# A change to a kernel

A Trainium2 kernel in raw Bass. Each change is traced through the code before it is run; then its result is given, and at the end why.

## The inputs

From the reference program:

~~~python
kernel_name = 'mk_xattn_ffn_d2_seqx_r4_e7d21c'
~~~

The reference program's inputs, by name, type and shape:

~~~text
x: float32 [4, 1024, 256]
ctx_1024: float32 [4, 154, 256]
mask_Bx1x1xS2_ik0: int32 [4, 1, 1, 154]
L0_xattn_W: float32 [256, 512]
L0_xattn_b: float32 [256]
L0_ffn_Wg: float32 [8, 256]
L0_ffn_W1: float32 [8, 512, 256]
L0_ffn_W2: float32 [8, 256, 512]
L0_ffn_W3: float32 [8, 512, 256]
L1_xattn_W_out: float32 [256, 256]
L1_ffn_w_gate: float32 [768, 256]
L1_ffn_w_up: float32 [768, 256]
L1_ffn_w_down: float32 [256, 768]
~~~

## The kernel

This version passes the check below. Parts that the changes do not touch are left out, as marked.

~~~python
from contextlib import ExitStack
import numpy as np
import concourse.bass as bass
from concourse import mybir
F32 = mybir.dt.float32
F32R = mybir.dt.float32r
BF16 = mybir.dt.bfloat16
I32 = mybir.dt.int32
U32 = mybir.dt.uint32
I16 = mybir.dt.int16
U16 = mybir.dt.uint16
ALU = mybir.AluOpType
ACT = mybir.ActivationFunctionType
AX = mybir.AxisListType
P = 128
B, L, D = 4, 1024, 256
N = B * L
NT = N // P
BT = L // P
DC = D // P
S2 = 154
SR = S2 - P
E, CAP, H = 8, 512, 512
# ... lines 24 to 27 left out
HEADS, HD = 16, 16
HI = 768
HIC = HI // P
DIGITS = 15
QB = 32
EPS = 1e-5
STEP = 4
NS = NT // STEP
C_ID, C_BLK, C_TRI = 0, P, 2 * P
# ... lines 37 to 42 left out
C_ONE = C_TILE + 2 * P
# ... lines 44 to 65 left out
class Chain:
    def __init__(self, eng, sem):
        self.eng, self.sem, self.n = eng, sem, 0
    def step(self, ins):
        ins.then_inc(self.sem, 1)
        self.n += 1
    def wait(self):
        self.eng.wait_ge(self.sem, self.n)
    def link(self, ins):
        self.step(ins)
        self.wait()
# ... lines 77 to 109 left out
def norm_variance(dve, ch, stats, mean, var, tmp):
    ch.link(dve.tensor_tensor(mean, stats[:, :, 1], stats[:, :, 4], ALU.add))
    ch.step(dve.tensor_scalar(mean, mean, 0.5, None, ALU.mult))
    ch.step(dve.tensor_tensor(tmp, stats[:, :, 1], stats[:, :, 4], ALU.subtract))
    ch.link(dve.tensor_tensor(var, stats[:, :, 2], stats[:, :, 5], ALU.add))
    ch.step(dve.tensor_scalar(var, var, 1.0 / D, EPS, ALU.mult, ALU.add))
    ch.link(dve.tensor_tensor(tmp, tmp, tmp, ALU.mult))
    ch.link(dve.scalar_tensor_tensor(var, tmp, 0.25, var, ALU.mult, ALU.add))
def norm_rstd(dve, ch, root, var, rstd, tmp):
    ch.link(dve.reciprocal(rstd, root))
    ch.link(dve.tensor_tensor(tmp, rstd, rstd, ALU.mult))
    ch.link(dve.tensor_tensor(tmp, tmp, var, ALU.mult))
    ch.link(dve.tensor_scalar(tmp, tmp, -0.5, 1.5, ALU.mult, ALU.add))
    ch.link(dve.tensor_tensor(rstd, rstd, tmp, ALU.mult))
def build(nc, a, out):
    with ExitStack() as ctx:
        def sem(name):
            return ctx.enter_context(nc.semaphore(name))
        def sb(stack, name, shape, dt=F32):
            return stack.enter_context(nc.sbuf_tensor(name, shape, dt))
        bank = [ctx.enter_context(nc.psum_tensor(f"bank{i}", [P, 1024], F32)) for i in range(4)]
        x3_dram = nc.dram_tensor("x3_dram", (N, D), F32, kind="Internal").ap()
        x2_dram = nc.dram_tensor("x2_dram", (N, D), F32, kind="Internal").ap()
        row_dram = nc.dram_tensor("row_dram", (N, ROW), F32, kind="Internal").ap()
        def tiles(dram):
            return dram.rearrange("(t p) d -> p t d", p=P)
# ... lines 136 to 145 left out
        ident = cst[:, C_ID:C_ID + P]
        ones = cst[:, C_ONE:C_ONE + P]
        x1 = sb(ctx, "x1", [P, NT, D])
        stats = sb(ctx, "stats", [P, NT, 6])
        mean = sb(ctx, "mean", [P, NT])
        rstd = sb(ctx, "rstd", [P, NT])
        var = sb(ctx, "var", [P, NT])
        root = sb(ctx, "root", [P, NT])
        tmp = sb(ctx, "tmp", [P, NT])
        idx = sb(ctx, "idx", [P, E, CT], U32)
        wupT = sb(ctx, "wupT", [P, DC, HI])
        wgateT = sb(ctx, "wgateT", [P, DC, HI])
        wdownT = sb(ctx, "wdownT", [P, HIC, D])
# ... lines 159 to 163 left out
        xr = sb(resid, "xr", [P, NT, D])
# ... lines 165 to 171 left out
        with ExitStack() as st:
            wx2T = sb(st, "wx2T", [P, DC, D])
            b_bc = sb(st, "b_bc", [P, D])
            ctx_lo = sb(st, "ctx_lo", [P, B, D])
            ctx_hi = sb(st, "ctx_hi", [SR, B, D])
# ... lines 177 to 183 left out
                def _(sp):
                    sp.dma_start(cst[:], a["cst"]).then_inc(cst_in, 16)
                    for b in range(B):
                        sp.dma_start(xr[:, b * BT:(b + 1) * BT, :],
                                     tiles(a["x"])[:, b * BT:(b + 1) * BT, :]).then_inc(x_in[b], 16)
                @block.scalar
                def _(act):
                    act.dma_start(ctx_lo[:], a["ctx"][:, 0:P, :].rearrange("b s d -> s b d")).then_inc(ctx_in, 16)
                    act.dma_start(ctx_hi[:], a["ctx"][:, P:S2, :].rearrange("b s d -> s b d")).then_inc(ctx_in, 16)
                    act.dma_start(wx2T[:], a["wx2T"].rearrange("(c p) e -> p c e", p=P)).then_inc(wx_in, 16)
                    act.dma_start(b_bc[:], a["b"].rearrange("(o d) -> o d", o=1).broadcast_to([P, D])).then_inc(wx_in, 16)
                    act.dma_start(wx1T[:], a["wx1T"].rearrange("(c p) e -> p c e", p=P)).then_inc(wx_in, 16)
                    act.dma_start(wgT[:], a["wgT"].rearrange("(c p) e -> p c e", p=P)).then_inc(wx_in, 16)
                    act.wait_ge(x_stat, NT + 1)
                    act.activation(root[:], var[:], ACT.Sqrt).then_inc(x_root, 1)
                    act.wait_ge(wx_in, 64)
# ... lines 200 to 241 left out
        with nc.Block() as block:
# ... lines 243 to 266 left out
            def _(pe):
                pe.sem_inc(b_t, 2)
                def turned(s, i):
                    pe.wait_ge(b_xn, s * STEP + STEP)
                    pe.wait_ge(b_xnT, s + 1)
                    for k in range(STEP):
                        for c in range(DC):
                            mm = pe.transpose(bank[i][:, (k * DC + c) * P:(k * DC + c + 1) * P],
                                              xn[i][:, k, c * P:(c + 1) * P], ident)
                    mm.then_inc(b_t, 1)
# ... lines 277 to 286 left out
            def _(act):
                act.sem_inc(b_xnT, 2)
                def copied(s, i):
                    act.wait_ge(b_t, s + 3)
                    act.copy(xnT[i][:].rearrange("p k c t -> p (k c t)"), bank[i][:, :]).then_inc(b_xnT, 1)
                act.preload_act_table(ACT.Sqrt)
                paired(act, NS, copied)
                act.wait_ge(b_var, 1)
                act.activation(root[:], var[:], ACT.Sqrt).then_inc(b_root, 1)
            @block.gpsimd
            def _(pool):
                for s in range(NS):
                    t = slice(s * STEP, (s + 1) * STEP)
                    b = s * STEP // BT
                    pool.tensor_tensor(x1[:, t, :], xr[:, t, :], bias[:, b:b + 1, :].broadcast_to([P, STEP, D]),
                                       ALU.add).then_inc(b_pre, 1)
        c_xn, c_t, c_xnT, c_mm, c_sc = (sem(n) for n in ("c_xn", "c_t", "c_xnT", "c_mm", "c_sc"))
        c_row = [sem(f"c_row{i}") for i in range(2)]
        with nc.Block() as block:
# ... lines 306 to 320 left out
            def _(sp):
                for i in range(2):
                    sp.sem_inc(c_row[i], 16)
                def written(s, i):
                    sp.wait_ge(c_xn, s * STEP + STEP)
                    sp.dma_start(tiles(row_dram)[:, bass.ds(s * STEP, STEP), 0:D], xn[i][:]).then_inc(c_row[i], 16)
                paired(sp, NS, written)
                for i in range(2):
                    sp.wait_ge(c_row[i], 16 + 16 * (NS // 2))
            @block.tensor
            def _(pe):
                pe.sem_inc(c_t, 2)
                def turned(s, i):
                    pe.wait_ge(c_xn, s * STEP + STEP)
                    pe.wait_ge(c_xnT, s + 1)
                    for k in range(STEP):
                        for c in range(DC):
                            mm = pe.transpose(bank[i][:, (k * DC + c) * P:(k * DC + c + 1) * P],
                                              xn[i][:, k, c * P:(c + 1) * P], ident)
                    mm.then_inc(c_t, 1)
# ... lines 341 to 350 left out
            def _(act):
                act.sem_inc(c_xnT, 2)
                def copied(s, i):
                    act.wait_ge(c_t, s + 3)
                    act.copy(xnT[i][:].rearrange("p k c t -> p (k c t)"), bank[i][:, :]).then_inc(c_xnT, 1)
                act.preload_act_table(ACT.Exp)
                paired(act, NS, copied)
        with ExitStack() as st:
# ... lines 359 to 379 left out
            wT = sb(st, "wT", [P, NT, E])
            idx32 = sb(st, "idx32", [32, E, 16], U32)
            sgn, cnt0, want, cnt, rowmax, negmax, star, need, sume, rsum = (small[:, i:i + 1] for i in range(10))
            d_dve, d_cnt, d_pe, d_act, d_bits, d_out = (sem(n) for n in ("d_dve", "d_cnt", "d_pe", "d_act", "d_bits", "d_out"))
            d_tot, d_wt, d_idx, d_x1 = sem("d_tot"), sem("d_wt"), sem("d_idx"), sem("d_x1")
# ... lines 385 to 387 left out
            with nc.Block() as block:
                @block.sync
                def _(sp):
                    sp.dma_start(digits[:], a["digits"]).then_inc(d_bits, 16)
                    for b in range(B):
                        t = slice(b * BT, (b + 1) * BT)
                        sp.dma_start(tiles(x2_dram)[:, t, :], x1[:, t, :]).then_inc(d_x1, 16)
                    sp.wait_ge(d_wt, 1)
                    sp.dma_start(tiles(row_dram)[:, :, D:ROW], wT[:]).then_inc(d_out, 16)
# ... lines 397 to 400 left out
                    sp.wait_ge(d_x1, 16 * B)
                @block.vector
                def _(dve):
# ... lines 404 to 473 left out
                    dve.engine_nop().then_inc(d_cnt, 1)
# ... lines 475 to 484 left out
                def _(act):
                    act.wait_ge(d_dve, 12)
                    act.activation(v[:], sg[:], ACT.Exp, bias=negmax).then_inc(d_act, 1)
                @block.tensor
                def _(pe):
# ... lines 490 to 503 left out
                    pe.transpose(bank[2][0:1, 0:P], rowmax, ident).then_inc(d_pe, 1)
                    pe.wait_ge(d_cnt, CB + 3)
                    pe.matmul(bank[2][:, 512:512 + E], ones[0:1, :], emax[:], start=True, stop=True).then_inc(d_pe, 1)
# ... lines 507 to 517 left out
                            for j in range(SEG):
                                n = (k * E + e) * SEG + j
                                mm = pe.matmul(bank[3][0:32, 512 + e * 32:512 + (e + 1) * 32], hot_hi[:, n, :],
                                               hot_lo[:, n, :, :].rearrange("p n l -> p (n l)"),
                                               start=(k + j == 0), stop=(k == 1 and j == SEG - 1))
# ... lines 523 to 531 stand in the diff
            wmax = sb(st, "wmax", [P, NW // QB])
            winv = sb(st, "winv", [P, NW // QB])
            w1 = [sb(st, f"w1_{i}", [P, DC, H]) for i in range(2)]
            w3 = [sb(st, f"w3_{i}", [P, DC, H]) for i in range(2)]
            w2 = [sb(st, f"w2_{i}", [P, HC, D]) for i in range(2)]
# ... lines 537 to 542 left out
            e_idx, e_xT, e_xc, e_h, e_gate, e_hT, e_y, e_yw, e_put = (
                sem(n) for n in ("e_idx", "e_xT", "e_xc", "e_h", "e_gate", "e_hT", "e_y", "e_yw", "e_put"))
            e_free = sem("e_free")
            e_go = sem("e_go")
            e_got = [sem(f"e_got{i}") for i in range(2)]
            e_w = [sem(f"e_w{i}") for i in range(2)]
            with nc.Block() as block:
                @block.sync
                def _(sp):
                    def weights(e, i):
                        sp.wait_ge(e_y, e + 1)
                        sp.dma_start(w1[i][:], a["w1T"][bass.ds(e, 1)].rearrange("o (c p) h -> p (o c) h", p=P)).then_inc(e_w[i], 16)
                        sp.dma_start(w3[i][:], a["w3T"][bass.ds(e, 1)].rearrange("o (c p) h -> p (o c) h", p=P)).then_inc(e_w[i], 16)
                        sp.dma_start(w2[i][:], a["w2T"][bass.ds(e, 1)].rearrange("o (c p) d -> p (o c) d", p=P)).then_inc(e_w[i], 16)
                    paired(sp, E, weights)
# ... lines 558 to 610 left out
                def _(act):
                    act.sem_inc(e_xc, 1)
                    def copied(e, i):
                        act.wait_ge(e_xT, e + 3)
                        act.copy(xgT[i][:].rearrange("p c t -> p (c t)"), bank[0][:, :]).then_inc(e_xc, 1)
# ... lines 616 to 623 left out
                    at = 0
# ... lines 625 to 632 left out
                def _(pe):
                    pe.sem_inc(e_xT, 2)
                    pe.sem_inc(e_y, 2)
                    def turned(e, i):
                        pe.wait_ge(e_got[i], e * (8 * CT) + (16 * CT - 8 * CT * i))
                        pe.wait_ge(e_xc, e + 1)
                        for c in range(DC):
                            for k in range(CT):
                                mm = pe.transpose(bank[0][:, c * CAP + k * P:c * CAP + (k + 1) * P],
                                                  xg[i][:, k, c * P:(c + 1) * P], ident)
                        mm.then_inc(e_xT, 1)
                    def ffn(e, i, more):
# ... lines 645 to 653 left out
                        if more:
                            turned(e + 1, 1 - i)
# ... lines 656 to 658 left out
                            for c in range(HC):
                                mm = pe.matmul(bank[3][:, k * D:(k + 1) * D], hT[:, c, k * P:(k + 1) * P], w2[i][:, c, :],
                                               start=(c == 0), stop=(c == HC - 1))
                        mm.then_inc(e_y, 1)
# ... lines 663 to 716 stand in the diff
            G, GH = 4, 4
            RR = GH * SR
            SW = 64
            PR = HEADS // 2
# ... lines 721 to 727 stand in the diff
            sc_lo, sc_rr = sb(st, "sc_lo", [P, B]), sb(st, "sc_rr", [RR, B])
            bi_lo, bi_rr, bi_hi = sb(st, "bi_lo", [P, B]), sb(st, "bi_rr", [RR, B]), sb(st, "bi_hi", [SR, B])
            anyv = sb(st, "anyv", [P, B])
            kx = [sb(st, f"kx{n}", [n, HEADS, SW], F32R) for n in (P, SR)]
            kxb = [sb(st, f"kxb{n}", [n, HEADS, MW], BF16) for n in (P, SR)]
            K = [sb(st, f"K{i}", [P, PR, 2, P], F32R) for i in range(2)]
            Kr = [sb(st, f"Kr{i}", [P, PR, RR], F32R) for i in range(2)]
            Kb = [sb(st, f"Kb{i}", [P, G, GH, S2], BF16) for i in range(2)]
            V = [sb(st, f"V{i}", [P, PR, 2, 2 * HD]) for i in range(2)]
            Vr = [sb(st, f"Vr{i}", [RR, G, GH, HD]) for i in range(2)]
# ... lines 738 to 757 stand in the diff
            units = G * (GH + 1)
            NKX, NKE = 12, 12
# ... lines 760 to 808 stand in the diff
                    for b in range(2):
                        bb = i * 2 + b
                        for r in range(2):
                            s = bb * 2 + r
# ... lines 813 to 815 left out
            with nc.Block() as block:
                @block.sync
                def _(sp):
                    def tails(b, i, at):
                        sp.wait_ge(g_done, b + 1)
                        for h in range(GH):
                            sp.dma_start(Vr[i][h * SR:(h + 1) * SR, :, h, :],
                                         a["ctx"][bass.ds(at, 1), P:S2, :].rearrange("o s (g h d) -> (o s) g h d", g=G, h=GH)[:, :, h, :]
                                         ).then_inc(g_vr[i], 16)
                    blocks(sp, lambda: tails(0, 0, 0), tails, lambda s, b, r, nx: None)
                    sp.wait_ge(g_vr[0], 16 * GH * 3)
                    sp.wait_ge(g_vr[1], 16 * GH * 2)
                @block.gpsimd
                def _(pool):
                    def keys(b, i, at):
                        pool.wait_ge(g_kt, b + 1)
                        pool.wait_ge(g_done, b + 1)
                        pool.sem_inc(g_go, 1)
                        for n, (c, bi) in enumerate(((ctx_lo, bi_lo), (ctx_hi, bi_hi))):
                            k = c[:, bass.ds(at, 1), :].rearrange("p o (h d) -> p (o h) d", d=HD)
                            pool.tensor_copy(kx[n][:, :, 0:HD], k).then_inc(g_kx, 1)
                            pool.tensor_copy(kx[n][:, :, HD:2 * HD], k).then_inc(g_kx, 1)
                            pool.tensor_copy(kxb[n][:, :, 0:HD], k).then_inc(g_kx, 1)
                            pool.tensor_copy(kxb[n][:, :, HD:HD + 1], bi[:, bass.ds(at, 1)].unsqueeze(1).broadcast_to([bi.shape[0], HEADS, 1])).then_inc(g_kx, 1)
                            pool.wait_ge(g_kx, b * NKX + n * 5 + 1)
                            pool.sem_inc(g_go, 1)
                            pool.tensor_tensor(kx[n][:, :, 2 * HD:3 * HD], k, kx[n][:, :, 0:HD].bitcast(F32), ALU.subtract).then_inc(g_kx, 1)
                        for h in range(2):
                            pool.tensor_copy(V[i][:, :, h, h * HD:(h + 1) * HD],
                                             ctx_lo[:, bass.ds(at, 1), :].rearrange("p o (n h d) -> p (o n) h d", h=2, d=HD)[:, :, h, :]).then_inc(g_kx, 1)
# ... lines 846 to 856 stand in the diff
                    def body(s, b, r, nx):
                        pool.wait_ge(g_tf, s * QT + QT)
                        split(s + 1)
                    blocks(pool, first, keys, body)
                @block.vector
                def _(dve):
                    def keys(b, i, at):
                        for n, col in enumerate((sc_lo, bi_lo, sc_rr, bi_rr)):
                            rows = P if n < 2 else RR
                            dve.wait_ge(g_done, b + 1)
                            dve.tensor_copy(mcol[i][0:rows, n:n + 1], col[:, bass.ds(at, 1)]).then_inc(g_mc, 1)
                        dve.wait_ge(g_kt, b + 2)
                        for t, src in enumerate((TB, MX)):
                            src = src[:].rearrange("p (n s) -> p n s", n=4)
                            for h in range(2):
                                rows = slice(h * SW, (h + 1) * SW)
                                dve.tensor_copy(K[i][rows, 4 * t:4 * t + 4, h, :], src[rows, :, 0:P]).then_inc(g_K, 1)
                                for o in range(2):
                                    at_ = (o * 2 + h) * SR
                                    dve.tensor_copy(Kr[i][rows, :, :].rearrange("p (t n o) r -> p t n o r", t=2, o=2)[:, t, :, o, at_:at_ + SR],
                                                    src[rows, :, :].rearrange("p (n o) s -> p n o s", o=2)[:, :, o, P:S2]).then_inc(g_K, 1)
# ... lines 878 to 884 stand in the diff
                                                  mean[:, bass.ds(t, 1)], rstd[:, bass.ds(t, 1)], ALU.subtract, ALU.mult).then_inc(done, 1)
                    def maximum(n, m):
                        dve.wait_ge(g_mx, n * 16 + m + 1)
                        k, g = m // G, m % G
# ... lines 889 to 897 stand in the diff
                        dve.reciprocal(d, d).then_inc(g_n, 1)
                        dve.wait_ge(g_n, s * 16 + h * 8 + k * 2 + 2)
                        dve.tensor_tensor(attT[h][:, k * P:(k + 1) * P], o, d, ALU.mult).then_inc(g_n, 1)
                    def first():
                        dve.sem_inc(g_red, 2)
# ... lines 903 to 916 stand in the diff
                        queries(n, nx)
                        for m in range(16):
                            maximum(n, m)
                            if m >= 8 and m % 2 == 0:
# ... lines 921 to 927 stand in the diff
                        dve.wait_ge(g_x3, s + 2)
                        for k in range(QT):
                            dve.bn_stats(stats[:, s * QT + k, :], xr[:, s * QT + k, :]).then_inc(g_st, 1)
                    blocks(dve, first, keys, body)
                @block.scalar
                def _(act):
                    act.preload_act_table(ACT.Exp)
                    def cast(n):
                        act.wait_ge(g_tb, n + 1)
                        act.copy(qTb[:].rearrange("p k g t -> p (k g t)"), TB[:].bitcast(BF16)).then_inc(g_qTb, 1)
                    def keys(b, i, at):
                        act.wait_ge(g_kt, b + 2)
                        act.wait_ge(g_done, b + 1)
                        for h in range(GH):
                            rows = slice(h * MW, (h + 1) * MW)
                            act.copy(Kb[i][rows, :, h, :], SP_[rows, 0:G * S2 // 2].bitcast(BF16).rearrange("p (g s) -> p g s", g=G)).then_inc(g_Kb, 1)
# ... lines 944 to 952 stand in the diff
                        act.sem_inc(g_p, 2)
                        act.sem_inc(g_ob, 1)
                        keys(0, 0, 0)
                        cast(0)
                        turned(0)
                    def body(s, b, r, nx):
                        if r == 0:
                            act.wait_ge(g_mc, s * 2 + 4)
                        for n in range(units):
                            h = n % (GH + 1)
                            act.wait_ge(g_s, s * units + n + 1)
                            act.wait_ge(g_pv, s * units + n + 1)
                            rows, at = (P, 0) if h < GH else (RR, 2)
                            act.activation(pr[n % 2][0:rows, :], SP_[0:rows, (n % 2) * half:(n % 2 + 1) * half], ACT.Exp,
                                           bias=mcol[b][0:rows, at + 1:at + 2], scale=mcol[b][0:rows, at:at + 1]).then_inc(g_p, 1)
# ... lines 968 to 975 left out
                def _(pe):
                    def keys(b, i, at):
                        pe.wait_ge(g_kx, b * NKX + NKX)
                        for n in range(PR):
                            dst = (TB, MX)[n // 4][:].bitcast(F32R)[:, (n % 4) * 256:(n % 4) * 256 + S2]
# ... lines 981 to 983 left out
                        for g in range(G):
                            dst = SP_[:, g * S2 // 2:(g + 1) * S2 // 2].bitcast(BF16)
                            four = [t[:, g * GH:(g + 1) * GH, :].rearrange("p h w -> p (h w)") for t in kxb]
                            pe.transpose(dst[:, 0:P], four[0], identb[:])
                            mm = pe.transpose(dst[:, P:S2], four[1], identb[0:SR, 0:SR])
                        mm.then_inc(g_kt, 1)
                    def turn_bf16(n):
                        pe.wait_ge(g_qb, n * QT + QT)
                        for k in range(QT):
                            for g in range(G):
                                mm = pe.transpose(TB[:].bitcast(BF16)[:, (k * G + g) * P:(k * G + g + 1) * P],
                                                  qb[:, k, g * GH:(g + 1) * GH, :].rearrange("p h w -> p (h w)"), identb[:])
                        mm.then_inc(g_tb, 1)
                    def maximum(n, i, m):
                        k, g = m // G, m % G
                        if m == 0:
                            pe.wait_ge(g_qTb, n + 1)
                        pe.wait_ge(g_red, n * 16 + m + 1)
                        for u in range(2):
                            mm = pe.matmul((MX, TB)[m % 2][:, u * half:u * half + 2 * S2], qTb[:, k, g, :],
                                           Kb[i][:, g, u * 2:u * 2 + 2, :].rearrange("p h s -> p (h s)"), start=True, stop=True)
                        mm.then_inc(g_mx, 1)
                    def turn(n):
                        pe.wait_ge(g_qx, n * 3 + 4)
# ... lines 1008 to 1014 stand in the diff
                            mm.then_inc(g_tf, 1)
                    def first():
                        pe.sem_inc(g_kt, 1)
                        pe.sem_inc(g_done, 2)
                        pe.sem_inc(g_pv, 2)
# ... lines 1020 to 1026 left out
                    def body(s, b, r, nx):
                        def score(n):
                            g, h = n // (GH + 1), n % (GH + 1)
                            pe.wait_ge(g_p, s * units + n + 1)
                            dst = SP_[:, (n % 2) * half:(n % 2 + 1) * half]
                            if h < GH:
                                at = g * GH + ORDER[h]
                                mm = pe.matmul(dst, K[b][:, at // 2, at % 2, :], qT[:, at // 2, :, :].rearrange("p k t -> p (k t)"),
                                               start=True, stop=True)
                            else:
                                for o in range(2):
                                    mm = pe.matmul(dst[0:RR, :], Kr[b][:, 2 * g + o, :], qT[:, 2 * g + o, :, :].rearrange("p k t -> p (k t)"),
                                                   start=(o == 0), stop=(o == 1))
                            mm.then_inc(g_s, 1)
                        def values(n):
                            g, h = n // (GH + 1), n % (GH + 1)
                            pe.wait_ge(g_p, s * units + n + 3)
                            if n == 0:
                                pe.wait_ge(g_x3, s + 1)
                            if n % (units // 2) == 0:
                                pe.wait_ge(g_ob, s * 2 + n // (units // 2) + 1)
                            if h < GH:
                                at = g * GH + ORDER[h]
                                rows = slice(at % 8 // 2 * 32, at % 8 // 2 * 32 + 32)
                                for o, w in enumerate((V[b][:, at // 2, at % 2, :], ones2[:, at % 2, :])):
                                    mm = pe.matmul(OO[rows, o * half:(o + 1) * half], w, pr[n % 2][:, :], start=(at % 2 == 0), stop=False,
                                                   skip_group_check=True)
                            else:
                                rows = slice(g % 2 * 64, g % 2 * 64 + 64)
                                for o, w in enumerate((Vr[b][:, g, :, :].rearrange("r h d -> r (h d)"), tailones[:])):
# ... lines 1057 to 1064 stand in the diff
                            pe.wait_ge(g_Kb, s * 2 + 6)
                        score(0)
                        for n in range(units):
                            if n == TURN_AT:
                                if r == 1:
# ... lines 1070 to 1077 left out
                        for k in range(QT):
                            pe.wait_ge(g_n, s * 16 + k * 2 + 11)
                            for c in range(DC):
                                mm = pe.matmul(OO[:, k * D:(k + 1) * D], attT[c][:, k * P:(k + 1) * P], woT[:, c, :],
                                               start=(c == 0), stop=(c == DC - 1))
                        mm.then_inc(g_pj, 1)
# ... lines 1084 to 1091 stand in the diff
        MAGIC = 1.5 * 2.0 ** 23
        xqT = x1[:].rearrange("p t d -> p (t d)").rearrange("p (c t) -> p c t", c=DC)
        with ExitStack() as st:
            xn = sb(st, "hxn", [P, NT, D])
            xq = [sb(st, f"xq{i}", [P, STEP, D]) for i in range(2)]
            h_x3, h_dve, h_var, h_root, h_xn, h_am, h_pe, h_xq, h_t, h_xqT = (
                sem("h_" + n) for n in "x3 dve var root xn am pe xq t xqT".split())
            with nc.Block() as block:
                @block.sync
                def _(sp):
                    for b in range(B):
                        t = slice(b * BT, (b + 1) * BT)
                        sp.dma_start(tiles(x3_dram)[:, t, :], xr[:, t, :]).then_inc(h_x3, 16)
                    sp.wait_ge(h_x3, 16 * B)
                @block.vector
                def _(dve):
                    ch = Chain(dve, h_dve)
                    norm_variance(dve, ch, stats, mean[:], var[:], tmp[:])
                    dve.engine_nop().then_inc(h_var, 1)
                    dve.wait_ge(h_root, 1)
                    norm_rstd(dve, ch, root[:], var[:], rstd[:], tmp[:])
                    def largest(s, i):
                        for k in range(STEP):
                            t = s * STEP + k
                            dve.tensor_scalar(xn[:, t, :], xr[:, t, :], mean[:, bass.ds(t, 1)], rstd[:, bass.ds(t, 1)],
                                              ALU.subtract, ALU.mult).then_inc(h_xn, 1)
# ... lines 1118 to 1131 left out
                def _(act):
                    act.preload_act_table(ACT.Sqrt)
                    act.wait_ge(h_var, 1)
                    act.activation(root[:], var[:], ACT.Sqrt).then_inc(h_root, 1)
                    act.sem_inc(h_xqT, 2)
                    def rounded(s, i):
                        act.wait_ge(h_t, s + 3)
                        act.activation(xqT[:, :, bass.ds(s * STEP * P, STEP * P)], bank[i][:].rearrange("p (c t) -> p c t", c=DC),
                                       ACT.Copy, bias=-MAGIC).then_inc(h_xqT, 1)
                    paired(act, NS, rounded)
                @block.tensor
                def _(pe):
                    spread_max(pe, h_dve, h_pe, 13)
                    pe.sem_inc(h_t, 2)
                    def turned(s, i):
                        pe.wait_ge(h_xq, s + 1)
                        pe.wait_ge(h_xqT, s + 1)
                        for k in range(STEP):
                            for c in range(DC):
                                mm = pe.transpose(bank[i][:, (c * STEP + k) * P:(c * STEP + k + 1) * P],
                                                  xq[i][:, k, c * P:(c + 1) * P], ident)
                        mm.then_inc(h_t, 1)
                    paired(pe, NS, turned)
# ... lines 1155 to 1163 left out
        u_mm, u_f, u_am, u_dve, u_pe, u_q = (sem("u_" + n) for n in "mm f am dve pe q".split())
        with nc.Block() as block:
# ... lines 1166 to 1197 left out
            def _(dve):
# ... lines 1199 to 1203 left out
                def scaled(base, turned, at):
                    dve.wait_ge(u_am, base + NC)
                    global_max(dve, ch, NC, u_pe, turned)
                    dve.wait_ge(u_pe, turned + 2)
# ... lines 1208 to 1221 left out
        with ExitStack() as st:
# ... lines 1223 to 1228 left out
            k_gq, k_sg, k_sq, k_g, k_am, k_dve, k_pe, k_go = (sem("k_" + n) for n in "gq sg sq g am dve pe go".split())
# ... lines 1230 to 1306 left out
                def _(pe):
                    spread_max(pe, k_dve, k_pe, 1)
                    spread_max(pe, k_dve, k_pe, 1 + 1 + 5 + 1)
        upst.close()
        with ExitStack() as st:
            OW = HIC * TB_
            xtmp = x1[:].rearrange("p t d -> p (t d)")
            oi = [xtmp[:, i * OW // 2:(i + 1) * OW // 2].bitcast(I16).rearrange("p (c t) -> p c t", c=HIC) for i in range(2)]
            x3, y = ([xtmp[:, OW + (2 * n + i) * STEP * D:OW + (2 * n + i + 1) * STEP * D].rearrange("p (k d) -> p k d", k=STEP)
# ... lines 1316 to 1355 left out
                def _(act):
                    def integers(s, i):
                        act.wait_ge(m_l, s + 1)
                        act.sem_inc(m_go, 1)
                        act.activation(oi[i], fb[:, :, bass.ds(s * TB_, TB_)], ACT.Copy, scale=qs[:, 9:10]).then_inc(m_i, 1)
                        act.wait_ge(m_i, s + 1)
                        act.wait_ge(m_mm, s + 1)
                        act.copy(oh[i][:], oi[i]).then_inc(m_h, 1)
                    paired(act, NB_, integers)
# ... lines 1365 to 1383 left out
def kernel(x, ctx_1024, mask_Bx1x1xS2_ik0, L0_xattn_W, L0_xattn_b, L0_ffn_Wg, L0_ffn_W1, L0_ffn_W2, L0_ffn_W3,
# ... lines 1385 to 1387 left out
    def turned(w):
        return np.ascontiguousarray(np.swapaxes(np.asarray(w), -1, -2))
# ... lines 1390 to 1409 left out
~~~

## The check

Each version is built for the chip and then run in the instruction-level simulator with its race detector on. The run must end, and the outputs must be finite and agree with the reference within bounds. A version can fail by a data race, a semaphore race, a deadlock, NaN or inf, wrong values, a read of memory that it has not written, or a refusal by the build. The simulator fills memory that was never written with NaN and refuses most reads of bytes that still belong to an earlier tile. The race detector takes semaphore waits and drains, with what follows from them, as order. Queue order serves between TensorE's matmuls and transposes, except in the row-tile case below; on another engine it does not order a compute instruction's write after an earlier compute instruction's read, whatever the distance. It also counts as data races, when nothing orders them, two engines on one PSUM bank and 32-partition quadrant, reads included; two matmuls from different row tiles of one tiling mode into one bank and quadrant; and two Pool instructions in which different Q7 cores both read or both write the same 16 partitions, the cores being counted from each operand's start partition. A wait on an engine's compute instruction covers its earlier compute instructions. Most reads of SBUF or PSUM bytes last written under another tensor's name are refused, padding included.

## Change 1, to the kernel above

~~~diff
--- before.py
+++ after.py
@@ -523,9 +523,8 @@
                     mm.then_inc(d_pe, 1)
         l0.close()
         NW = 2 * HIC * D + DC * HI
-        quant = ctx.enter_context(ExitStack())
-        wn = sb(quant, "wn", [P, NW])
-        wblk = wn[:].rearrange("p (n q) -> p n q", q=QB)
+        wn = x1[:].rearrange("p t d -> p (t d)")[:, 0:NW]
+        wblk = wn.rearrange("p (n q) -> p n q", q=QB)
         f_w, f_dve = sem("f_w"), sem("f_dve")
         with ExitStack() as st:
             wi = sb(st, "wi", [P, NW], I16)
@@ -663,54 +662,6 @@
                     turned(0, 0)
                     chained(pe, E, ffn)
         with ExitStack() as st:
-            f_in = [sem(f"f_in{b}") for b in range(B)]
-            f_norm, f_st, f_root, f_var, f_cp, f_wt = (sem(n) for n in ("f_norm", "f_st", "f_root", "f_var", "f_cp", "f_wt"))
-            with nc.Block() as block:
-                @block.sync
-                def _(sp):
-                    for b in range(B):
-                        t = slice(b * BT, (b + 1) * BT)
-                        sp.dma_start(xr[:, t, :], tiles(x2_dram)[:, t, :]).then_inc(f_in[b], 16)
-                @block.scalar
-                def _(act):
-                    for i, wT in enumerate((wupT, wgateT)):
-                        for c in range(DC):
-                            act.wait_ge(f_wt, i * DC + c + 1)
-                            act.copy(wT[:, c, :], bank[i * DC + c][:, 0:HI]).then_inc(f_cp, 1)
-                    for g in range(2):
-                        act.wait_ge(f_wt, 2 * DC + g + 1)
-                        act.copy(wdownT[:, g * 3:g * 3 + 3, :], bank[g][:, 0:3 * D].rearrange("p (c d) -> p c d", c=3)).then_inc(f_cp, 1)
-                    act.wait_ge(f_var, 1)
-                    act.activation(root[:], var[:], ACT.Sqrt).then_inc(f_root, 1)
-                @block.vector
-                def _(dve):
-                    ch = Chain(dve, f_norm)
-                    for b in range(B):
-                        dve.wait_ge(f_in[b], 16)
-                        for t in range(b * BT, (b + 1) * BT):
-                            dve.bn_stats(stats[:, t, :], xr[:, t, :]).then_inc(f_st, 1)
-                    dve.wait_ge(f_st, NT)
-                    norm_variance(dve, ch, stats, mean[:], var[:], tmp[:])
-                    dve.engine_nop().then_inc(f_var, 1)
-                    dve.wait_ge(f_root, 1)
-                    norm_rstd(dve, ch, root[:], var[:], rstd[:], tmp[:])
-                @block.tensor
-                def _(pe):
-                    for i in range(2):
-                        for c in range(DC):
-                            for n in range(HIC):
-                                w = wn[:, i * HIC * D + n * D + c * P:i * HIC * D + n * D + (c + 1) * P]
-                                mm = pe.transpose(bank[i * DC + c][:, n * P:(n + 1) * P], w, ident)
-                            mm.then_inc(f_wt, 1)
-                    pe.wait_ge(f_cp, 2 * DC)
-                    for g in range(2):
-                        for c in range(3):
-                            for n in range(DC):
-                                at = 2 * HIC * D + n * HI + (g * 3 + c) * P
-                                mm = pe.transpose(bank[g][:, c * D + n * P:c * D + (n + 1) * P], wn[:, at:at + P], ident)
-                        mm.then_inc(f_wt, 1)
-        quant.close()
-        with ExitStack() as st:
             QT = 4
             QN = QT * P
             NQ = N // QN
@@ -721,7 +672,14 @@
             MROW = 3 * HD
             MW = 32
             woT = sb(st, "woT", [P, DC, D])
-            ctx_lo = sb(st, "actx_lo", [P, B, D])
+            free = x1[:].rearrange("p t d -> p (t d)")
+            def place(at, n):
+                return free[:, at * QN:(at + n) * QN]
+            pr = [place(i, 1) for i in range(2)]
+            ob = [place(2 + 2 * i, 2) for i in range(2)]
+            attT = [place(6 + i, 1) for i in range(2)]
+            q = place(8, 2).rearrange("p (t h d) -> p t h d", t=QT, h=HEADS)
+            ctx_lo = place(10, 2).rearrange("p (b d) -> p b d", b=B)
             ctx_hi = sb(st, "actx_hi", [SR, B, D])
             mk_lo, mk_rr, mk_hi = sb(st, "mk_lo", [P, B], I32), sb(st, "mk_rr", [RR, B], I32), sb(st, "mk_hi", [SR, B], I32)
             va_lo, va_rr, va_hi = sb(st, "va_lo", [P, B]), sb(st, "va_rr", [RR, B]), sb(st, "va_hi", [SR, B])
@@ -738,20 +696,16 @@
             mcol = [sb(st, f"mcol{i}", [P, 4]) for i in range(2)]
             ones2 = sb(st, "ones2", [P, 2, 2 * HD])
             tailones = sb(st, "tailones", [RR, GH * HD])
-            q = sb(st, "q", [P, QT, HEADS, HD])
             qb = sb(st, "qb", [P, QT, HEADS, MW], BF16)
             qx = sb(st, "qx", [P, QT, HEADS, SW], F32R)
             qTb = sb(st, "qTb", [P, QT, G, P], BF16)
             qT = sb(st, "qT", [P, PR, QT, P], F32R)
-            pr = [sb(st, f"pr{i}", [P, QN]) for i in range(2)]
-            ob = [sb(st, f"ob{i}", [P, 2 * QN]) for i in range(2)]
-            attT = [sb(st, f"attT{i}", [P, QN]) for i in range(2)]
             identb = sb(st, "identb", [P, P], BF16)
             identr = sb(st, "identr", [P, P], F32R)
             g_in, g_dve, g_mk, g_any, g_pool, g_set = (sem(n) for n in ("g_in", "g_dve", "g_mk", "g_any", "g_pool", "g_set"))
-            (g_q, g_qb, g_qx, g_tb, g_qTb, g_mx, g_red, g_tf, g_qTa, g_qTd, g_s, g_p, g_pv, g_n, g_pj, g_x3, g_kx, g_kt,
+            (g_q, g_qb, g_qx, g_tb, g_qTb, g_mx, g_red, g_tf, g_qTa, g_s, g_p, g_pv, g_n, g_pj, g_x3, g_kx, g_kt,
              g_K, g_Kb, g_mc, g_done, g_go, g_ob, g_st) = (sem("g_" + n) for n in (
-                "q qb qx tb qTb mx red tf qTa qTd s p pv n pj x3 kx kt K Kb mc done go ob st".split()))
+                "q qb qx tb qTb mx red tf qTa s p pv n pj x3 kx kt K Kb mc done go ob st".split()))
             g_vr = [sem(f"g_vr{i}") for i in range(2)]
             TB, MX, SP_, OO = bank
             half = 512
@@ -760,49 +714,88 @@
             ORDER = (0, 2, 1, 3)
             TURN_AT = 2
             MAX_AT = 4
+            f_in = [sem(f"f_in{b}") for b in range(B)]
+            f_norm, f_st, f_root, f_var, f_cp, f_wt = (sem(n) for n in ("f_norm", "f_st", "f_root", "f_var", "f_cp", "f_wt"))
             with nc.Block() as block:
                 @block.sync
                 def _(sp):
-                    sp.dma_start(ctx_lo[:], a["ctx"][:, 0:P, :].rearrange("b s d -> s b d")).then_inc(g_in, 16)
-                    sp.dma_start(ctx_hi[:], a["ctx"][:, P:S2, :].rearrange("b s d -> s b d")).then_inc(g_in, 16)
-                    sp.dma_start(woT[:], a["woT"].rearrange("(c p) e -> p c e", p=P)).then_inc(g_in, 16)
-                    sp.dma_start(tailones[:], a["tail"]).then_inc(g_in, 16)
-                    sp.dma_start(mk_lo[:], a["maskT"][0:P, :]).then_inc(g_mk, 16)
-                    sp.dma_start(mk_hi[:], a["maskT"][P:S2, :]).then_inc(g_mk, 16)
+                    for b in range(B):
+                        t = slice(b * BT, (b + 1) * BT)
+                        sp.dma_start(xr[:, t, :], tiles(x2_dram)[:, t, :]).then_inc(f_in[b], 16)
+                @block.scalar
+                def _(act):
+                    act.dma_start(ctx_lo, a["ctx"][:, 0:P, :].rearrange("b s d -> s b d")).then_inc(g_in, 16)
+                    act.dma_start(ctx_hi[:], a["ctx"][:, P:S2, :].rearrange("b s d -> s b d")).then_inc(g_in, 16)
+                    act.dma_start(woT[:], a["woT"].rearrange("(c p) e -> p c e", p=P)).then_inc(g_in, 16)
+                    act.dma_start(tailones[:], a["tail"]).then_inc(g_in, 16)
+                    act.dma_start(mk_lo[:], a["maskT"][0:P, :]).then_inc(g_mk, 16)
+                    act.dma_start(mk_hi[:], a["maskT"][P:S2, :]).then_inc(g_mk, 16)
                     for h in range(GH):
-                        sp.dma_start(mk_rr[h * SR:(h + 1) * SR, :], a["maskT"][P:S2, :]).then_inc(g_mk, 16)
-                    sp.wait_ge(g_in, 64)
+                        act.dma_start(mk_rr[h * SR:(h + 1) * SR, :], a["maskT"][P:S2, :]).then_inc(g_mk, 16)
+                    for i, wT in enumerate((wupT, wgateT)):
+                        for c in range(DC):
+                            act.wait_ge(f_wt, i * DC + c + 1)
+                            act.copy(wT[:, c, :], bank[i * DC + c][:, 0:HI]).then_inc(f_cp, 1)
+                    for g in range(2):
+                        act.wait_ge(f_wt, 2 * DC + g + 1)
+                        act.copy(wdownT[:, g * 3:g * 3 + 3, :], bank[g][:, 0:3 * D].rearrange("p (c d) -> p c d", c=3)).then_inc(f_cp, 1)
+                    act.wait_ge(f_var, 1)
+                    act.activation(root[:], var[:], ACT.Sqrt).then_inc(f_root, 1)
+                    act.wait_ge(g_in, 64)
+                @block.vector
+                def _(dve):
+                    ch_a = Chain(dve, g_dve)
+                    dve.wait_ge(g_mk, 16 * 6)
+                    for m, va in ((mk_lo, va_lo), (mk_hi, va_hi), (mk_rr, va_rr)):
+                        ch_a.step(dve.tensor_scalar(va[:], m[:], 0.0, None, ALU.not_equal))
+                    ch_a.step(dve.tensor_copy(identb[:], ident))
+                    ch_a.step(dve.tensor_copy(identr[:], ident))
+                    ch = Chain(dve, f_norm)
+                    for b in range(B):
+                        dve.wait_ge(f_in[b], 16)
+                        for t in range(b * BT, (b + 1) * BT):
+                            dve.bn_stats(stats[:, t, :], xr[:, t, :]).then_inc(f_st, 1)
+                    dve.wait_ge(f_st, NT)
+                    norm_variance(dve, ch, stats, mean[:], var[:], tmp[:])
+                    dve.engine_nop().then_inc(f_var, 1)
+                    dve.wait_ge(f_root, 1)
+                    norm_rstd(dve, ch, root[:], var[:], rstd[:], tmp[:])
+                    dve.wait_ge(g_any, 1)
+                    ch_a.link(dve.tensor_scalar(anyv[:], SP_[:, 0:B], 0.0, None, ALU.is_gt))
+                    for va, bi, n in ((va_lo, bi_lo, P), (va_hi, bi_hi, SR), (va_rr, bi_rr, RR)):
+                        ch_a.link(dve.tensor_tensor(bi[:], va[:], anyv[0:n, :], ALU.subtract))
+                        ch_a.link(dve.tensor_scalar(bi[:], bi[:], 1e20, None, ALU.mult))
+                    for va, s_ in ((va_lo, sc_lo), (va_rr, sc_rr)):
+                        ch_a.link(dve.tensor_scalar(s_[:], va[:], 1.0 / 16, None, ALU.mult))
+                    dve.wait_ge(g_pool, 17)
+                    for t in kx:
+                        ch_a.step(dve.tensor_copy(t[:, :, MROW:MROW + 1], ones[0:t.shape[0], 0:HEADS].unsqueeze(2)))
+                    ch_a.step(dve.memset(qb[:, :, :, HD:HD + 1], 1.0))
+                    for h in range(2):
+                        ch_a.step(dve.memset(ones2[:, h, h * HD:(h + 1) * HD], 1.0))
+                    ch_a.wait()
+                @block.tensor
+                def _(pe):
+                    for i in range(2):
+                        for c in range(DC):
+                            for n in range(HIC):
+                                w = wn[:, i * HIC * D + n * D + c * P:i * HIC * D + n * D + (c + 1) * P]
+                                mm = pe.transpose(bank[i * DC + c][:, n * P:(n + 1) * P], w, ident)
+                            mm.then_inc(f_wt, 1)
+                    pe.wait_ge(f_cp, 2 * DC)
+                    for g in range(2):
+                        for c in range(3):
+                            for n in range(DC):
+                                at = 2 * HIC * D + n * HI + (g * 3 + c) * P
+                                mm = pe.transpose(bank[g][:, c * D + n * P:c * D + (n + 1) * P], wn[:, at:at + P], ident)
+                        mm.then_inc(f_wt, 1)
+                    pe.wait_ge(g_dve, 3)
+                    pe.matmul(SP_[:, 0:B], ones, va_lo[:], start=True, stop=False)
+                    pe.matmul(SP_[:, 0:B], ones[0:SR, :], va_hi[:], start=False, stop=True).then_inc(g_any, 1)
                 @block.gpsimd
                 def _(pool):
                     for t in (*K, *Kr, *Kb, *V, *Vr, *kx, *kxb, qx, qb, ones2):
                         pool.memset(t[:].bitcast(F32) if t.dtype == F32R else t[:], 0.0).then_inc(g_pool, 1)
-                @block.vector
-                def _(dve):
-                    ch = Chain(dve, g_dve)
-                    dve.wait_ge(g_mk, 16 * 6)
-                    for m, va in ((mk_lo, va_lo), (mk_hi, va_hi), (mk_rr, va_rr)):
-                        ch.step(dve.tensor_scalar(va[:], m[:], 0.0, None, ALU.not_equal))
-                    ch.step(dve.tensor_copy(identb[:], ident))
-                    ch.step(dve.tensor_copy(identr[:], ident))
-                    dve.wait_ge(g_any, 1)
-                    ch.link(dve.tensor_scalar(anyv[:], TB[:, 0:B], 0.0, None, ALU.is_gt))
-                    for va, bi, n in ((va_lo, bi_lo, P), (va_hi, bi_hi, SR), (va_rr, bi_rr, RR)):
-                        ch.link(dve.tensor_tensor(bi[:], va[:], anyv[0:n, :], ALU.subtract))
-                        ch.link(dve.tensor_scalar(bi[:], bi[:], 1e20, None, ALU.mult))
-                    for va, s_ in ((va_lo, sc_lo), (va_rr, sc_rr)):
-                        ch.link(dve.tensor_scalar(s_[:], va[:], 1.0 / 16, None, ALU.mult))
-                    dve.wait_ge(g_pool, 17)
-                    for t in kx:
-                        ch.step(dve.tensor_copy(t[:, :, MROW:MROW + 1], ones[0:t.shape[0], 0:HEADS].unsqueeze(2)))
-                    ch.step(dve.memset(qb[:, :, :, HD:HD + 1], 1.0))
-                    for h in range(2):
-                        ch.step(dve.memset(ones2[:, h, h * HD:(h + 1) * HD], 1.0))
-                    ch.wait()
-                @block.tensor
-                def _(pe):
-                    pe.wait_ge(g_dve, 3)
-                    pe.matmul(TB[:, 0:B], ones, va_lo[:], start=True, stop=False)
-                    pe.matmul(TB[:, 0:B], ones[0:SR, :], va_hi[:], start=False, stop=True).then_inc(g_any, 1)
             def blocks(eng, first, key_prep, body):
                 first()
                 with eng.Fori(0, B // 2, 1) as i:
@@ -846,11 +839,11 @@
                     def split(n):
                         pool.wait_ge(g_q, n * QT + QT)
                         pool.sem_inc(g_go, 1)
-                        pool.tensor_copy(qx[:, :, :, 0:HD], q[:]).then_inc(g_qx, 1)
-                        pool.tensor_copy(qx[:, :, :, 2 * HD:3 * HD], q[:]).then_inc(g_qx, 1)
+                        pool.tensor_copy(qx[:, :, :, 0:HD], q).then_inc(g_qx, 1)
+                        pool.tensor_copy(qx[:, :, :, 2 * HD:3 * HD], q).then_inc(g_qx, 1)
                         pool.wait_ge(g_qx, n * 3 + 2)
                         pool.sem_inc(g_go, 1)
-                        pool.tensor_tensor(qx[:, :, :, HD:2 * HD], q[:], qx[:, :, :, 0:HD].bitcast(F32), ALU.subtract).then_inc(g_qx, 1)
+                        pool.tensor_tensor(qx[:, :, :, HD:2 * HD], q, qx[:, :, :, 0:HD].bitcast(F32), ALU.subtract).then_inc(g_qx, 1)
                     def first():
                         keys(0, 0, 0)
                         split(0)
@@ -878,7 +871,7 @@
                     def queries(n, at):
                         dve.wait_ge(g_tb, n)
                         dve.wait_ge(g_qx, n * 3 + 1)
-                        for dst, done in ((qb[:, :, :, 0:HD], g_qb), (q[:], g_q)):
+                        for dst, done in ((qb[:, :, :, 0:HD], g_qb), (q, g_q)):
                             for k in range(QT):
                                 t = at * QT + k
                                 dve.tensor_scalar(dst[:, k, :, :], xr[:, bass.ds(t, 1), :].rearrange("p o (h d) -> p (o h) d", d=HD),
@@ -889,9 +882,6 @@
                         dve.tensor_reduce(qx[:, k, g * GH:(g + 1) * GH, MROW].rearrange("p (u h) -> p u h", u=2),
                                           (MX, TB)[m % 2][:].rearrange("p (u x) -> p u x", u=2)[:, :, 0:2 * S2].rearrange("p u (h s) -> p u h s", h=2),
                                           AX.X, ALU.max, negate=True).then_inc(g_red, 1)
-                    def turned(n):
-                        dve.wait_ge(g_tf, n * QT + QT)
-                        dve.tensor_copy(qT[:, :, QT - 1, :], TB[:].rearrange("p (n t) -> p n t", n=PR)).then_inc(g_qTd, 1)
                     def divided(s, h, k):
                         dve.wait_ge(g_ob, s * 2 + h + 2)
                         o, d = (ob[h][:, w * QN + k * P:w * QN + (k + 1) * P] for w in range(2))
@@ -903,14 +893,13 @@
                         dve.sem_inc(g_n, 1)
                         dve.sem_inc(g_x3, 1)
                         dve.sem_inc(g_qx, 1)
-                        for dst, done in ((qb[:, :, :, 0:HD], g_qb), (q[:], g_q)):
+                        for dst, done in ((qb[:, :, :, 0:HD], g_qb), (q, g_q)):
                             for k in range(QT):
                                 dve.tensor_scalar(dst[:, k, :, :], xr[:, k, :].rearrange("p (h d) -> p h d", d=HD),
                                                   mean[:, k:k + 1], rstd[:, k:k + 1], ALU.subtract, ALU.mult).then_inc(done, 1)
                         keys(0, 0, 0)
                         for m in range(16):
                             maximum(0, m)
-                        turned(0)
                     def body(s, b, r, nx):
                         n = s + 1
                         dve.wait_ge(g_x3, s + 1)
@@ -921,7 +910,6 @@
                                 divided(s, 0, (m - 8) // 2)
                         for k in range(QT):
                             divided(s, 1, k)
-                        turned(n)
                         dve.wait_ge(g_pj, s + 1)
                         x = xr[:, bass.ds(s * QT, QT), :]
                         dve.tensor_tensor(x, x, OO[:].rearrange("p (k d) -> p k d", k=QT), ALU.add).then_inc(g_x3, 1)
@@ -944,9 +932,9 @@
                     def outputs(s, h):
                         act.wait_ge(g_pv, s * units + (h + 1) * (units // 2) + 2)
                         act.wait_ge(g_n, s * 16 + h * 8 + 1)
-                        act.copy(ob[h][:], OO[:]).then_inc(g_ob, 1)
+                        act.copy(ob[h], OO[:]).then_inc(g_ob, 1)
                     def turned(n):
-                        for f in range(QT - 1):
+                        for f in range(QT):
                             act.wait_ge(g_tf, n * QT + f + 1)
                             act.copy(qT[:, :, f, :], (MX, TB)[f % 2][:].rearrange("p (n t) -> p n t", n=PR)).then_inc(g_qTa, 1)
                     def first():
@@ -1008,7 +996,7 @@
                         pe.wait_ge(g_red, n * 16 + 18)
                         for f in range(QT):
                             if f >= 2:
-                                pe.wait_ge(g_qTa, n * 3 + f - 1)
+                                pe.wait_ge(g_qTa, n * QT + f - 1)
                             for m in range(PR):
                                 mm = pe.transpose((MX, TB)[f % 2][:].bitcast(F32R)[:, m * P:(m + 1) * P],
                                                   qx[:, f, 2 * m:2 * m + 2, :].rearrange("p h w -> p (h w)"), identr[:])
@@ -1057,8 +1045,7 @@
                                     mm = pe.matmul(OO[rows, o * half:(o + 1) * half], w, pr[n % 2][0:RR, :], start=False, stop=True,
                                                    skip_group_check=True)
                             mm.then_inc(g_pv, 1)
-                        pe.wait_ge(g_qTa, s * 3 + 3)
-                        pe.wait_ge(g_qTd, s + 1)
+                        pe.wait_ge(g_qTa, s * QT + QT)
                         if r == 0:
                             pe.wait_ge(g_vr[b], s * 16 - 32 * b + 64)
                         if r == 1:
@@ -1084,8 +1071,7 @@
                         if r == 1:
                             pe.sem_inc(g_done, 1)
                     def next_keys(b, i, at):
-                        pe.wait_ge(g_qTa, b * 6)
-                        pe.wait_ge(g_qTd, b * 2)
+                        pe.wait_ge(g_qTa, b * 2 * QT)
                         keys(b, i, at)
                     blocks(pe, first, next_keys, body)
         QMAX = 32767.0
~~~

### Trace

1. The hunks, in order.
 - `wn` becomes `x1[:].rearrange(...)[:, 0:NW]`, and `wblk` a view of it.
 - The separate block that reloads `xr`, transposes the weights and makes statistics goes away, with `quant.close()`.
 - `ctx_lo`, `q`, `pr`, `ob`, `attT` become slices of x1, through `place`. Semaphore `g_qTd` goes.
 - One merged setup block: sp loads xr; act issues the other loads, the copies and the Sqrt; DVE runs `ch_a` and `ch`; PE transposes and counts the mask in `SP_` instead of `TB`; Pool memsets.
 - `q[:]` becomes `q`, and `ob[h][:]` becomes `ob[h]`.
 - DVE `turned` is removed, and act `turned` runs `range(QT)`.
 - PE waits use `g_qTa` with factor QT; `next_keys` waits `b * 2 * QT`.

2. x1 map, in fp32 columns. x1 has 32*256 = 8192. NW = 2*6*256 + 2*768 = 4608, so wn is 0..4608, and 4608/32 = 144 whole blocks. With QN = 512: pr 0..1024, ob 1024..3072, attT 3072..4096, q 4096..5120, ctx_lo 5120..6144. All fit and the slices are disjoint. Shapes: q is 4*16*16 = 1024, ctx_lo 4*256 = 1024, ob 2*512. Everything is fp32, as before, and the bytes carry the one name x1. SBUF use falls: wn and these six groups cost nothing now.

3. Does wn overwrite x1 while it is still read? x1 goes out by `sp.dma_start(tiles(x2_dram)[:, t, :], x1[:, t, :])`, and sp ends with `sp.wait_ge(d_x1, 16 * B)`, in a block before the expert block, where wn is filled. The lines that fill wn are left out; no printed line of the expert block reads x1, and the rows gathered there come from elsewhere. On the printed lines the old content is dead.

4. Does anything in the merged block write 0..4608 while PE reads wn? The only x1 write there is the ctx_lo load, at 5120..6144. The next block writes pr and ob from act and q and attT from DVE. Act has waited `f_wt` up to 2*2+1+1 = 6, the last transpose. DVE has waited `g_any`, which PE signals after all transposes. A wait on a PE matmul or transpose covers the earlier ones, so both writers are ordered even without the block's end.

5. Who writes ctx_lo before Pool's `keys`? Act's four `g_in` loads make 64, and act ends with `act.wait_ge(g_in, 64)`. Mask loads: 2 + 4 = 6, so `16 * 6` is met exactly when all have landed. The Trainium skill's DMA page says that only the full increment means all data landed; both waits are for full totals.

6. Banks in the merged block. PE fills bank[0..3], signalling f_wt 1..4; act copies each, f_cp 1..4. PE waits `f_cp >= 4`, then refills bank[0] and bank[1], f_wt 5 and 6. Then `pe.matmul(SP_[:, 0:B], ...)` writes bank[2], whose act reader was the third copy, covered by f_cp 4. Bank[0] could still be under act's wdown copy, yet the matmul no longer targets it. DVE reads SP_ only after `g_any`. The start flag clears the has_written bits of bank[2]'s first 2 KiB on written quadrants, where no group is open. No conflict is left there.

7. Can the merged block hang? DVE first waits g_mk (act's DMA issues stand ahead of act's waits), makes 5 steps of g_dve, then f_in, then `f_root`. Act reaches Sqrt after f_wt 6 and f_var. PE reaches f_wt 6 needing only f_cp. PE's `g_dve >= 3` is met by the first three mask steps. DVE's `g_any` then comes. Pool gives 2*7 + 3 = 17 memsets, matching `g_pool, 17`. There is no cycle. `ch_a` and `ch` use separate semaphores, so neither count is disturbed; identb and identr are consumed in the next block, after `ch_a.wait()`.

8. The fourth qT copy. PE's `turn` puts f = 0,1,2,3 into MX, TB, MX, TB; act copies `(MX, TB)[f % 2]`, the same choice, into `qT[:, :, f, :]`. Per turn g_qTa rises by 4. For n = 0: f = 2 waits 1 (copy 0 freed MX), f = 3 waits 2 (copy 1 freed TB). For n = 3: 13 and 14, after 12 from earlier turns. Body s waits `s * QT + QT`: s = 0 needs 4, s = 7 needs 32. Thus all four columns are there before `score(0)`, and TB and MX are free before any maximum or bf16 turn. Act's f = 3 waits g_tf n*4+4, which needs no later act work, so no cycle within the turn.

9. `next_keys`: old waits were b*6 and b*2, that is 2b turns of three act copies and one DVE copy. The new b*8 is 2b turns of four. By body s = 2b-1, before turn 2b, exactly 2b turns exist, so the wait is reachable and complete.

10. What did DVE's removed `wait_ge(g_tf, n * QT + QT)` protect? DVE writes `qx[..., MROW]` in `maximum(n, m)`, and PE `turn(n-1)` reads that column. Does anything order it now? Each DVE maximum starts with `dve.wait_ge(g_mx, n * 16 + m + 1)`. PE's maxima of n read K by qTb after its body-start `g_qTa` wait, `s * QT + QT`, which can be met only by the copies of turn n-1. So maximum(n) on PE follows turn(n-1), and the g_mx wait covers it. For n = 1, m = 0: g_mx 17 implies g_qTa 4 and turn(0) read. Closed.

11. Other things behind that wait. Pool's `split(s+1)` keeps its own g_tf wait. DVE's write of qb waits g_tb n, of q waits g_qx n*3+1. The xr addition waits g_pj, which also precedes the next attT writes. Act's write of qT's last column waits g_tf, and the PE turn follows the scores that read qT, as for columns 0 to 2. DVE's maximum reads of TB precede the turn by `g_red n*16+18` = 2 + 16(n+1).

12. Leftovers. `g_qTd` appears in no remaining printed line. bass.ds on rearranged x1 views is already used with xqT, so ctx_lo's slicing is legal. Pool's reads of q and ctx_lo are SBUF. The h block's xqT overwrites x1 only after attention.

13. Weighing: no fault is found. The riskiest access is DVE's qx MROW write without its g_tf wait; the `g_mx` wait closes it, with PE's `g_qTa` wait ahead of its maxima. The remaining doubt is hidden x1 use in the expert block. The forecast is a pass.

Verdict before the run: it passes the check (chance of passing: 86 in 100).

### Result

The version passed the check.

## Why change 1 passed

A near version failed with a data race:

~~~text
PsumBankConflict: PSUM bank conflict (core 0): PE WRITE(bank0) and the earlier Activation READ(bank0) both use PSUM bank 1, partitions 0-31, and nothing orders them: the earlier instruction is Activation instruction #83 and engine PE is only synchronized with Activation instructions through #82.
Prior Instruction I-2293 : ACT TensorCopy wait:S[f_wt]>=5 out=[dt.float32@wdownT_set:[[1536, 128], [1, 768]]] in=[dt.float32@bank0_set:[[1024, 128], [1, 768]]]  update:S[f_cp]++1
[cut]
~~~

From that version to this one:

~~~diff
--- before.py
+++ after.py
@@ -762,5 +762,5 @@
                     norm_rstd(dve, ch, root[:], var[:], rstd[:], tmp[:])
                     dve.wait_ge(g_any, 1)
-                    ch_a.link(dve.tensor_scalar(anyv[:], TB[:, 1000:1000 + B], 0.0, None, ALU.is_gt))
+                    ch_a.link(dve.tensor_scalar(anyv[:], SP_[:, 0:B], 0.0, None, ALU.is_gt))
                     for va, bi, n in ((va_lo, bi_lo, P), (va_hi, bi_hi, SR), (va_rr, bi_rr, RR)):
                         ch_a.link(dve.tensor_tensor(bi[:], va[:], anyv[0:n, :], ALU.subtract))
@@ -791,6 +791,6 @@
                         mm.then_inc(f_wt, 1)
                     pe.wait_ge(g_dve, 3)
-                    pe.matmul(TB[:, 1000:1000 + B], ones, va_lo[:], start=True, stop=False)
-                    pe.matmul(TB[:, 1000:1000 + B], ones[0:SR, :], va_hi[:], start=False, stop=True).then_inc(g_any, 1)
+                    pe.matmul(SP_[:, 0:B], ones, va_lo[:], start=True, stop=False)
+                    pe.matmul(SP_[:, 0:B], ones[0:SR, :], va_hi[:], start=False, stop=True).then_inc(g_any, 1)
                 @block.gpsimd
                 def _(pool):
~~~

The likeliest place to break was the mask count. Before the change a block of its own ran it in `TB`, after the weight-transpose block had ended, so that block boundary kept act's copies apart from it. Merged, PE reaches `pe.matmul(SP_[:, 0:B], ...)` having waited for act's copies only by `pe.wait_ge(f_cp, 2 * DC)`, that is f_cp 4, while act's two wdown copies (f_cp 5 and 6) may still read `bank[0]` and `bank[1]`.

The near version wrote `TB[:, 1000:1000 + B]`. Those columns differ from the copy's 0 to 767, but a 1024-column tensor spans two 2 KiB banks: columns 512 to 767 and 1000 to 1003 share PSUM bank 1. The message names exactly that pair: the copy with `wait:S[f_wt]>=5` and a PE write, PE being synchronized only through the preceding Activation instruction.

`SP_` is `bank[2]`. Its last act reader is the third copy, covered by f_cp 4, and DVE reads it only after `g_any`. The deciding rule, conflict by bank and 32-partition quadrant rather than by address, stands in the message and in the Trainium skill's PSUM page. That page says such an overlap raises a hardware error on trn2; neither version's run shows the chip.

The trace in hindsight. Step 6 decided it: f_cp 4 covers `bank[2]`'s reader, while `bank[0]` may still be under the wdown copy.

Two slips change nothing. Step 2 says "these six groups"; pr, ob, attT, q and ctx_lo are five. Step 10 says PE's maxima "read K by qTb"; the matmul reads `qTb` and `Kb[i]`, not `K`.

Step 3 rested on left-out lines for what the expert block reads, and step 9 partly so for where the key preparation is called. The pass settles both for the simulator. Step 13 ranked the qx write riskiest; the near run instead points at the bank of the mask count. Its closing by `g_mx` recounts correctly.

To carry over. When two blocks are merged, check each PSUM write that the block boundary used to order against the other engines' last reads of the same 2 KiB bank and quadrant, counting which semaphore value covers each reader; disjoint columns are not enough.
